# A change to a kernel

A Trainium2 kernel in Tile for eight cores. Each change is traced through the code before it is run; then its result is given, and at the end why.

## The inputs

From the reference program:

~~~python
kernel_name = 'mk_seq_postln_d1_jaxref_r8_4d3ddc'
~~~

The reference program's inputs, by name, type and shape, before any split over the cores:

~~~text
L0_attn_x: bfloat16 [16, 512, 128]
L0_attn_Wq: bfloat16 [128, 128]
L0_attn_Wk: bfloat16 [128, 128]
L0_attn_Wv: bfloat16 [128, 128]
L0_attn_Wo: bfloat16 [128, 128]
L0_attn_bo: bfloat16 [128]
L0_ffn_gamma: bfloat16 [128]
L0_ffn_beta: bfloat16 [128]
L0_ffn_Wg: bfloat16 [8, 128]
L0_ffn_W1: bfloat16 [8, 128, 512]
L0_ffn_b1: bfloat16 [8, 512]
L0_ffn_W2: bfloat16 [8, 512, 128]
L0_ffn_b2: bfloat16 [8, 128]
~~~

## The kernel

This version passes the check below.

~~~python
from contextlib import ExitStack
import ml_dtypes
import numpy as np
import concourse.bass as bass
import concourse.tile as tile
from concourse import mybir
from concourse.libnrt import (
    PhysicalAddress,
    get_dma_mask_from_physical,
    logical_to_physical_core_id,
)
BF = mybir.dt.bfloat16
F32 = mybir.dt.float32
ALU = mybir.AluOpType
ACT = mybir.ActivationFunctionType
AX = mybir.AxisListType
ET = mybir.EngineType
_N_CORES = 8
EPS = 1e-5
NB, S, D = 2, 512, 128
H, HD = 16, 8
E, F = 8, 512
def input_shard_spec():
    return {"L0_attn_x": (("core_a", "core_b", "hbm"), None, None)}
def _const_tables():
    p = np.arange(128)
    ident = np.eye(128, dtype=np.float32)
    maskv = (p[:, None] // 32 == np.arange(32)[None, :] // 8).astype(np.float32)
    tri = (np.arange(32)[None, :] >= p[:, None] % 32).astype(np.float32)
    maskk = np.repeat(((p[:, None] % 32) // 8 == np.arange(4)[None, :]), 32, axis=1).astype(np.float32)
    return np.concatenate([ident, maskk, maskv, tri], axis=1).astype(ml_dtypes.bfloat16)
UNITS = [[0]] + [[i, 16 - i] for i in range(1, 8)] + [[8]]
STEPS = [(kbs, pr) for kbs in UNITS for pr in range(2)]
SCALE = float(1.0 / np.sqrt(8.0))
def kernel(tc: tile.TileContext, ins: dict, outs: list) -> None:
    nc = tc.nc
    cbf_d = nc.inline_tensor(_const_tables(), name="cbf")
    with ExitStack() as ctx:
        _body(tc, nc, ctx, ins, outs[0], cbf_d)
def _body(tc, nc, ctx, ins, out, cbf_d):
    x = ins["L0_attn_x"]
    V, P, A, T = nc.vector, nc.gpsimd, nc.scalar, nc.tensor
    const = ctx.enter_context(tc.sbuf_pool(name="const", bufs=1))
    work = ctx.enter_context(tc.sbuf_pool(name="work", bufs=2))
    ptp = ctx.enter_context(tc.sbuf_pool(name="ptp", bufs=9))
    hp = ctx.enter_context(tc.sbuf_pool(name="hp", bufs=3))
    drp = ctx.enter_context(tc.tile_pool(name="drp", bufs=2, space=bass.MemoryType.DRAM))
    ps_m = ctx.enter_context(tc.psum_pool(name="ps_m", bufs=2))
    actx = ctx.enter_context(ExitStack())
    ps_sc = actx.enter_context(tc.psum_pool(name="ps_sc", bufs=2, reuse_waits="tile"))
    ps_nd = actx.enter_context(tc.psum_pool(name="ps_nd", bufs=1, reuse_waits="tile"))
    ctx.enter_context(tc.manual_schedule())
    x_sb = [const.tile([128, 4, D], BF, name=f"x_sb{b}") for b in range(NB)]
    cbf = const.tile([128, 320], BF, name="cbf_sb")
    wq = const.tile([128, 128], BF, name="wq")
    wk = const.tile([128, 128], BF, name="wk")
    wv = const.tile([128, 128], BF, name="wv")
    wo = const.tile([128, 128], BF, name="wo")
    nc.sync.dma_start(out=x_sb[0][:], in_=x[0].rearrange("(p t) d -> p t d", t=4))
    A.dma_start(out=cbf[:], in_=cbf_d[:])
    nc.sync.dma_start(out=wk[:], in_=ins["L0_attn_Wk"][:])
    A.dma_start(out=wq[:], in_=ins["L0_attn_Wq"][:])
    nc.sync.dma_start(out=wv[:], in_=ins["L0_attn_Wv"][:])
    nc.sync.dma_start(out=x_sb[1][:], in_=x[1].rearrange("(p t) d -> p t d", t=4))
    nc.sync.dma_start(out=wo[:], in_=ins["L0_attn_Wo"][:])
    ident = cbf[:, 0:128]
    maskk = cbf[:, 128:256].rearrange("p (j c) -> p j c", j=4)
    maskv = cbf[:, 256:288]
    tri = cbf[:, 288:320]
    dummy = const.tile([128, 512], BF, name="dummy")
    V.memset(dummy[:], 0.0)
    warm = const.tile([128, 1], F32, name="warm")
    V.memset(warm[:], 0.0)
    A.activation(warm[:], warm[:], ACT.Tanh)
    A.activation(warm[:], warm[:], ACT.Exp)
    nhalf = const.tile([128, 8], F32, name="nhalf")
    P.memset(nhalf[:], -0.5)
    bo_bc = const.tile([128, D], BF, name="bo_bc")
    P.dma_start(out=bo_bc[:], in_=ins["L0_attn_bo"][:].partition_broadcast(128))
    gam = const.tile([128, 1], BF, name="gam")
    bet = const.tile([128, 1], BF, name="bet")
    P.dma_start(out=gam[:], in_=ins["L0_ffn_gamma"][:].rearrange("(d o) -> d o", o=1))
    P.dma_start(out=bet[:], in_=ins["L0_ffn_beta"][:].rearrange("(d o) -> d o", o=1))
    wg = const.tile([8, 128], BF, name="wg")
    P.dma_start(out=wg[:], in_=ins["L0_ffn_Wg"][:])
    b1sb = const.tile([32, 128], BF, name="b1sb")
    P.dma_start(out=b1sb[:], in_=ins["L0_ffn_b1"].rearrange("e (c p) -> (e c) p", p=128))
    b2sb = const.tile([8, 128], BF, name="b2sb")
    P.dma_start(out=b2sb[:], in_=ins["L0_ffn_b2"][:])
    w1 = const.tile([128, E, F], BF, name="w1")
    w2 = const.tile([128, E, 4, D], BF, name="w2")
    for e in range(0, E, 2):
        nc.sync.dma_start(out=w1[:, e:e + 2, :], in_=ins["L0_ffn_W1"][e:e + 2].rearrange("e d f -> d e f"))
        nc.sync.dma_start(out=w2[:, e:e + 2], in_=ins["L0_ffn_W2"][e:e + 2].rearrange("e (c p) d -> p e c d", p=128))
    xb = [const.tile([128, 4, D], F32, name=f"xb{b}") for b in range(NB)]
    qt = [const.tile([128, S], BF, name=f"qt{b}") for b in range(NB)]
    xt = [const.tile([128, S], BF, name=f"xt{b}") for b in range(NB)]
    kbd = [const.tile([128, 16, 4, 32], BF, name=f"kbd{b}") for b in range(NB)]
    vbd = [const.tile([128, 16, 4, 32], BF, name=f"vbd{b}") for b in range(NB)]
    wgt = const.tile([128, 8], BF, name="wgt")
    b1t = const.tile([128, 32], F32, name="b1t")
    gt = [const.tile([128, 4, 8], F32, name=f"gt{b}") for b in range(NB)]
    x2 = [const.tile([128, 4, D], F32, name=f"x2{b}") for b in range(NB)]
    xnt = [const.tile([128, S], BF, name=f"xnt{b}") for b in range(NB)]
    acc = [const.tile([128, 4, D], F32, name=f"acc{b}") for b in range(NB)]
    attnT = [const.tile([128, 16, 32], BF, name=f"attnT{b}") for b in range(NB)]
    mine = [const.tile([128, 4, D], BF, name=f"mine{b}") for b in range(NB)]
    recv = [const.tile([128, _N_CORES, 4, D], BF, name=f"recv{b}") for b in range(NB)]
    def prep_small():
        t = ps_m.tile([128, 512], BF, name="misc")
        T.transpose(t[:, 0:8], wg[:], ident[0:8, 0:8])
        T.transpose(t[:, 8:40], b1sb[:], ident[0:32, 0:32])
        V.tensor_copy(out=wgt[:], in_=t[:, 0:8])
        V.tensor_copy(out=b1t[:], in_=t[:, 8:40])
    def prep_xt(b):
        t = ps_m.tile([128, 4, 128], BF, name="misc")
        for i in range(4):
            T.transpose(t[:, i], x_sb[b][:, i, :], ident)
        V.tensor_copy(out=xt[b][:].rearrange("d (p t) -> d t p", t=4), in_=t[:])
    kt = [const.tile([128, 16, 32], BF, name=f"kt{b}") for b in range(NB)]
    def evac(eng, o, i):
        if eng is A:
            A.copy(out=o, in_=i)
        else:
            eng.tensor_copy(out=o, in_=i)
    def prep_k(b, eng):
        t = ps_m.tile([128, 512], F32, name="misc")
        T.matmul(t[:], wk[:], xt[b][:], start=True, stop=True)
        evac(eng, kt[b][:].rearrange("p k c -> p (k c)"), t[:])
    def prep_kbd(b, k4, eng):
        eng.tensor_tensor(out=kbd[b][:, k4 * 4:k4 * 4 + 4], in0=kt[b][:, k4 * 4:k4 * 4 + 4].unsqueeze(2).to_broadcast([128, 4, 4, 32]),
                          in1=maskk.unsqueeze(1).to_broadcast([128, 4, 4, 32]), op=ALU.mult)
    def prep_q(b, eng):
        t = ps_m.tile([128, 512], F32, name="misc")
        T.matmul(t[:], wq[:], xt[b][:], start=True, stop=True)
        evac(eng, qt[b][:], t[:])
    def prep_v(b, k4):
        t = ps_m.tile([128, 512], F32, name="misc")
        for i in range(4):
            kb = k4 * 4 + i
            for j in range(4):
                T.matmul(t[32 * j:32 * j + 32, i * 128:(i + 1) * 128], xt[b][:, kb * 32:kb * 32 + 32], wv[:],
                         start=True, stop=True, skip_group_check=True)
        V.tensor_tensor(out=vbd[b][:, k4 * 4:k4 * 4 + 4].rearrange("p k g c -> p (k g) c"),
                        in0=t[:].rearrange("p (a c) -> p a c", c=32),
                        in1=maskv.unsqueeze(1).to_broadcast([128, 16, 32]), op=ALU.mult)
    sct, ptt, ndt = {}, {}, {}
    def wid(kbs):
        return sum(512 - 32 * kb for kb in kbs)
    def att_s(b, n):
        kbs, pr = STEPS[n]
        sc = ps_sc.tile([128, 2, 512], F32, name="sc")
        c0 = 0
        for kb in kbs:
            w = 512 - 32 * kb
            for gi in range(2):
                g = pr * 2 + gi
                T.matmul(sc[:, gi, c0:c0 + w], kbd[b][32 * g:32 * g + 32, kb].rearrange("p j c -> p (j c)"),
                         qt[b][32 * g:32 * g + 32, 32 * kb:512], start=True, stop=True)
            c0 += w
        pt = ptp.tile([128, 2, 512], BF, name="pt")
        A.activation(pt[:, :, 0:c0], sc[:, :, 0:c0], ACT.Exp, scale=SCALE)
        ptt[b, n] = pt
    def att_tri(b, n):
        kbs, pr = STEPS[n]
        pt = ptt[b, n]
        c0 = 0
        for kb in kbs:
            V.tensor_tensor(out=pt[:, :, c0:c0 + 32], in0=pt[:, :, c0:c0 + 32],
                            in1=tri.unsqueeze(1).to_broadcast([128, 2, 32]), op=ALU.mult)
            c0 += 512 - 32 * kb
    def att_pv(b, u):
        kbs = UNITS[u]
        pts = [ptt.pop((b, 2 * u + pr)) for pr in range(2)]
        if b not in ndt:
            ndt[b] = [ps_nd.tile([128, S], F32, name=f"nd{i}") for i in range(2)]
        if u and not (b == 0 and 3 <= u <= 6):
            for g in range(4):
                T.matmul(ndt[b][0][32 * g:32 * g + 32, 0:320], dummy[:, 0:32], dummy[:, 0:320], start=False, stop=False,
                         skip_group_check=True)
        c0 = 0
        for kb in kbs:
            w = 512 - 32 * kb
            for half in range(2):
                for g in range(4):
                    dn = half ^ (g // 2)
                    lhs = maskv if dn else vbd[b][:, kb, g, :]
                    T.matmul(ndt[b][dn][32 * g:32 * g + 32, 32 * kb:512], lhs, pts[g // 2][:, g % 2, c0:c0 + w],
                             start=kb == 0, stop=kb == 8, skip_group_check=True)
            c0 += w
    rect, att_t, scr = {}, {}, {}
    def att_norm(b):
        num, den = ndt[b]
        dt_ = work.tile([128, 16, 4, 8], F32, name="dent")
        rc = work.tile([128, 16, 4], F32, name="rc")
        rec = work.tile([128, S], F32, name="rec")
        at = work.tile([128, 16, 32], BF, name="at")
        scr[b] = drp.tile([128, S], BF, name="scr")
        V.transpose(dt_[:].rearrange("p k j d -> p (k j d)"), den[:])
        V.reciprocal(rc[:], dt_[:, :, :, 0])
        V.transpose(rec[:].rearrange("p (k j d) -> p k j d", j=4, d=8), rc[:].unsqueeze(3).to_broadcast([128, 16, 4, 8]))
        yield
        V.tensor_tensor(out=at[:].rearrange("p i q -> p q i"), in0=num[:].rearrange("p (q i) -> p q i", i=16),
                        in1=rec[:].rearrange("p (q i) -> p q i", i=16), op=ALU.mult)
        nc.sync.dma_start(out=scr[b][:], in_=at[:].rearrange("p i q -> p (i q)"))
        src = scr[b][:].rearrange("(h d) (q c) -> d q h c", d=8, c=32)
        for i in range(8):
            eng = P if i % 3 == 2 else nc.sync
            eng.dma_start(out=attnT[b][i::8], in_=src[i])
        yield
    xdone, accd = set(), set()
    def ffn_pre(b):
        pj = ps_m.tile([128, 4, D], F32, name="misc")
        av = attnT[b][:].rearrange("p h c -> p (h c)")
        for t in range(4):
            T.matmul(pj[:, t], av[:, t::4], wo[:], start=True, stop=True)
        z = work.tile([128, 4, D], F32, name="z")
        V.tensor_tensor(out=z[:], in0=pj[:], in1=xb[b][:], op=ALU.add)
        st = work.tile([128, 4, 6], F32, name="st")
        mv = work.tile([128, 4, 2], F32, name="mv")
        for i in range(4):
            V.bn_stats(st[:, i], z[:, i])
        yield
        for i in range(4):
            V.bn_aggr(mv[:, i], st[:, i])
        vv = work.tile([128, 2, 4], F32, name="vv")
        V.tensor_scalar(vv[:, 0], mv[:, :, 1], EPS, None, op0=ALU.add)
        V.tensor_scalar(vv[:, 1], mv[:, :, 1], 1.0 + EPS, EPS * EPS, op0=ALU.mult, op1=ALU.add)
        rr = work.tile([128, 2, 4], F32, name="rr")
        for k in (1, 0):
            P.tensor_tensor(out=rr[:, k], in0=vv[:, k], in1=nhalf[:, 0:4], op=ALU.pow)
        r1x2 = work.tile([128, 4], F32, name="r1x2")
        P.tensor_scalar(r1x2[:], rr[:, 0], 2.0, None, op0=ALU.mult)
        for i in range(4):
            P.tensor_scalar(x2[b][:, i], z[:, i], mv[:, i, 0:1], r1x2[:, i:i + 1], op0=ALU.subtract, op1=ALU.mult)
        yield
        yield
        xh = work.tile([128, 4, D], BF, name="xh")
        for i in range(4):
            V.tensor_scalar(xh[:, i], z[:, i], mv[:, i, 0:1], rr[:, 1, i:i + 1], op0=ALU.subtract, op1=ALU.mult)
        yield
        t = ps_m.tile([128, 512], BF, name="misc")
        for i in range(4):
            T.transpose(t[:, i * 128:(i + 1) * 128], xh[:, i, :], ident)
        V.tensor_scalar(xnt[b][:], t[:], gam[:], bet[:], op0=ALU.mult, op1=ALU.add)
        xdone.add(b)
        yield
        yield
        lg = ps_m.tile([128, 4, 8], F32, name="misc")
        for i in range(4):
            T.matmul(lg[:, i], xnt[b][:, i * 128:(i + 1) * 128], wgt[:], start=True, stop=True)
        lgs = work.tile([128, 4, 8], F32, name="lgs")
        V.tensor_copy(out=lgs[:], in_=lg[:])
        m8 = work.tile([128, 4, 8], F32, name="m8")
        for i in range(4):
            V.max(m8[:, i], lgs[:, i])
        ex = work.tile([128, 4, 8], F32, name="ex")
        V.tensor_tensor(out=ex[:], in0=lgs[:], in1=m8[:, :, 0:1].to_broadcast([128, 4, 8]), op=ALU.subtract)
        msk = work.tile([128, 4, 8], F32, name="msk")
        V.tensor_tensor(out=msk[:], in0=lgs[:], in1=m8[:, :, 1:2].to_broadcast([128, 4, 8]), op=ALU.is_ge)
        yield
        yield
        A.activation(ex[:], ex[:], ACT.Tanh, scale=0.5)
        yield
        V.tensor_scalar(ex[:], ex[:], -1.0, 1.0, op0=ALU.mult, op1=ALU.add)
        V.reciprocal(ex[:], ex[:])
        V.tensor_scalar(ex[:], ex[:], 2.0, -1.0, op0=ALU.mult, op1=ALU.add)
        zs = work.tile([128, 4], F32, name="zs")
        V.tensor_reduce(zs[:], ex[:], axis=AX.X, op=ALU.add)
        V.tensor_tensor(out=ex[:], in0=ex[:], in1=msk[:], op=ALU.mult)
        ts = work.tile([128, 4], F32, name="ts")
        V.tensor_reduce(ts[:], ex[:], axis=AX.X, op=ALU.add)
        V.scalar_tensor_tensor(ts[:], zs[:], 1e-9, ts[:], op0=ALU.mult, op1=ALU.add)
        V.reciprocal(ts[:], ts[:])
        V.tensor_tensor(out=gt[b][:], in0=ex[:], in1=ts[:].unsqueeze(2).to_broadcast([128, 4, 8]), op=ALU.mult)
        gtb = work.tile([128, 4, 8], BF, name="gtb")
        V.tensor_copy(out=gtb[:], in_=gt[b][:])
        yield
        yield
        t = ps_m.tile([128, 512], BF, name="misc")
        for i in range(4):
            T.transpose(t[0:8, i * 128:(i + 1) * 128], gtb[:, i, :], ident)
        gtt = work.tile([8, S], BF, name="gtt")
        V.tensor_copy(out=gtt[:], in_=t[0:8, :])
        yield
        yield
        t = ps_m.tile([128, 4, D], F32, name="misc")
        for i in range(4):
            T.matmul(t[:, i], gtt[:, i * 128:(i + 1) * 128], b2sb[:], start=True, stop=True)
        V.tensor_tensor(out=acc[b][:], in0=t[:], in1=x2[b][:], op=ALU.add)
        accd.add(b)
        yield
    htt = {}
    def moe_up(b, e, c):
        if c == 0:
            htt[b, e] = hp.tile([128, 4, S], BF, name="ht")
        ht = htt[b, e]
        hps = mpool[0].tile([128, 512], F32, name="hps")
        T.matmul(hps[:], w1[:, e, c * 128:(c + 1) * 128], xnt[b][:], start=True, stop=True)
        A.activation(ht[:, c], hps[:], ACT.Gelu_apprx_tanh, bias=b1t[:, e * 4 + c:e * 4 + c + 1])
    yt = {}
    def moe_down(b, e, i, late=False):
        ht = htt[b, e]
        if i == 0:
            yt[0] = mpool[1].tile([128, 4, D], F32, name="y")
        y = yt[0]
        for c in range(4):
            T.matmul(y[:, i], ht[:, c, i * 128:(i + 1) * 128], w2[:, e, c], start=c == 0, stop=c == 3)
        if late:
            combine(b, e, y, (i,))
        elif i == 3:
            pend.append((b, e, y, range(4)))
    pend = []
    def combine(b, e, y, ks):
        for k in ks:
            V.scalar_tensor_tensor(acc[b][:, k], y[:, k], gt[b][:, k, e:e + 1], acc[b][:, k], op0=ALU.mult, op1=ALU.add)
    def flush():
        while pend and pend[0][0] in accd:
            combine(*pend.pop(0))
    def warmup(n, cols):
        for _ in range(n):
            T.matmul(wps[0][:, 0:cols], dummy[:, 0:128], dummy[:, 0:cols], start=True, stop=True, skip_group_check=True)
    def final_ln(b, lo=0, hi=4):
        n = hi - lo
        st = work.tile([128, 4, 6], F32, name="stf")
        mv = work.tile([128, 4, 2], F32, name="mvf")
        for i in range(lo, hi):
            V.bn_stats(st[:, i], acc[b][:, i])
        yield
        for i in range(lo, hi):
            V.bn_aggr(mv[:, i], st[:, i])
        v3 = work.tile([128, 4], F32, name="v3")
        V.tensor_scalar(v3[:, 0:n], mv[:, lo:hi, 1], EPS, None, op0=ALU.add)
        r3 = work.tile([128, 4], F32, name="r3")
        P.tensor_tensor(out=r3[:, 0:n], in0=v3[:, 0:n], in1=nhalf[:, 0:n], op=ALU.pow)
        yield
        yield
        yield
        for i in range(lo, hi):
            V.tensor_scalar(mine[b][:, i], acc[b][:, i], mv[:, i, 0:1], r3[:, i - lo:i - lo + 1], op0=ALU.subtract, op1=ALU.mult)
        yield
    def send(cc, b):
        recv_sem = cc.sems[b]
        for arm in tc.SwitchCoreId(engines=[ET.Pool, ET.SP], n=128):
            rank = arm.logical % 8
            root = logical_to_physical_core_id(arm.logical - rank, arm.node_id_4)
            ra = PhysicalAddress.from_phys(root, node_id=arm.node_id_4)
            if rank != 0:
                mask = get_dma_mask_from_physical(arm.pa.phys, root)
                cc.remote_dma(recv[b][:, rank], mine[b][:], remote_sem=recv_sem, pid=ra.pnc,
                              routing_id=ra.rid, dma_engine_mask=mask)
            else:
                if b == 0:
                    cc.wait_entry_barrier(synchronizes=[recv[0][:], recv[1][:]])
                o = out.rearrange("(r b) (p t) d -> b p r (t d)", b=NB, t=4)[b]
                nc.sync.dma_start(out=o[:, 0], in_=mine[b][:].rearrange("p t d -> p (t d)"))
                total = 0
                for r in range(1, 8):
                    src = logical_to_physical_core_id(arm.logical + r, arm.node_id_4)
                    total += bin(get_dma_mask_from_physical(src, root)).count("1")
                cc.wait_inc(recv_sem, total, acquire=[recv[b][:]])
                nc.sync.dma_start(out=o[:, 1:8], in_=recv[b][:, 1:8].rearrange("p r t d -> p r (t d)"))
    mpool = []
    order = [0, 3, 1, 2]
    def prep1():
        prep_small()
        yield
        prep_xt(1)
        yield
        prep_k(1, V)
        yield
        prep_q(1, V)
        for k4 in order:
            prep_kbd(1, k4, P)
        yield
        for k4 in order:
            yield from until(lambda: cur[0][1] % 2 == 1)
            prep_v(1, k4)
            yield
    def until(f):
        while not f():
            yield
    cur = [None]
    ndt[0] = [ps_nd.tile([128, S], F32, name=f"nd{i}") for i in range(2)]
    wps = [ndt[0][0]]
    warmup(6, 512)
    prep_xt(0)
    warmup(1, 512)
    tk = ps_m.tile([128, 16, 32], F32, name="misc")
    tkf = tk[:].rearrange("p k c -> p (k c)")
    T.matmul(tkf, wk[:], xt[0][:], start=True, stop=True)
    V.tensor_tensor(out=kbd[0][:, 0:4], in0=tk[:, 0:4].unsqueeze(2).to_broadcast([128, 4, 4, 32]),
                    in1=maskk.unsqueeze(1).to_broadcast([128, 4, 4, 32]), op=ALU.mult)
    prep_q(0, A)
    A.copy(out=kt[0][:].rearrange("p k c -> p (k c)"), in_=tkf)
    warmup(2, 512)
    for k4 in order[1:]:
        prep_kbd(0, k4, P)
    for b in range(NB):
        P.tensor_tensor(out=xb[b][:], in0=x_sb[b][:], in1=bo_bc[:].unsqueeze(1).to_broadcast([128, 4, D]), op=ALU.add)
    jobs = []
    def tick():
        for q in list(jobs):
            while q:
                try:
                    next(q[0])
                    break
                except StopIteration:
                    q.pop(0)
            if not q:
                jobs.remove(q)
    def idle(n):
        for _ in range(n):
            yield
    seq = [(b, n) for b in range(NB) for n in range(18)]
    vat = {0: 0, 3: 3, 5: 1, 7: 2}
    for idx, (b, n) in enumerate(seq):
        att_s(b, n)
        if b == 0 and n in vat:
            prep_v(0, vat[n])
        cur[0] = (b, n)
        if (b, n) == (0, 6):
            jobs.append([prep1()])
        tick()
        if idx:
            att_tri(*seq[idx - 1])
        if n % 2 == 1 and idx > 1:
            pb, pn = seq[idx - 2]
            if (b, n) not in ((1, 3), (1, 5)):
                att_pv(pb, pn // 2)
        if (b, n) == (1, 1):
            jobs.append([att_norm(0), idle(8), ffn_pre(0)])
        if b == 1 and n in (5, 6):
            att_pv(1, n - 5)
    att_tri(*seq[-1])
    att_pv(1, 8)
    for _ in att_norm(1):
        pass
    while 0 not in xdone:
        tick()
    actx.close()
    mpool.append(ctx.enter_context(tc.psum_pool(name="ps_h", bufs=4, reuse_waits="tile")))
    mpool.append(ctx.enter_context(tc.psum_pool(name="ps_y", bufs=2, reuse_waits="tile")))
    ups = [(b, e, c) for b in range(NB) for e in range(E) for c in range(4)]
    for _ in range(6):
        moe_up(*ups.pop(0))
        tick()
    jobs.append([idle(6), ffn_pre(1)])
    def moe(k):
        b, e, i = k // 32, (k // 4) % 8, k % 4
        if ups:
            moe_up(*ups.pop(0))
        if i == 0:
            while len(pend) > 1:
                flush()
                if len(pend) > 1:
                    tick()
        moe_down(b, e, i, late=k >= 60)
        flush()
        if k == 34:
            jobs.append([final_ln(0)])
        tick()
        flush()
    for k in range(56):
        moe(k)
    with tc.collective(replica_groups=[list(range(8))], shared_outs=[recv[0][:], recv[1][:]], sems=2) as cc:
        send(cc, 0)
        for k in range(56, 64):
            moe(k)
        for _ in final_ln(1):
            pass
        send(cc, 1)
~~~

## The check

Each version is built for the chip and then run in the instruction-level simulator with its race detector on. The run must end, and the outputs must be finite and agree with the reference within bounds. A version can fail by a data race, a semaphore race, a deadlock, NaN or inf, wrong values, a read of memory that it has not written, or a refusal by the build. The simulator fills memory that was never written with NaN and refuses most reads of bytes that still belong to an earlier tile. Tile gives a tile its slot at its first write; tiles of one tag take their slots in the order in which the code first writes them, while other ready work may be reordered; a deadlock over slots is found when the kernel is built.

## Change 1, to the kernel above

~~~diff
--- before.py
+++ after.py
@@ -43,7 +43,7 @@
     const = ctx.enter_context(tc.sbuf_pool(name="const", bufs=1))
     work = ctx.enter_context(tc.sbuf_pool(name="work", bufs=2))
     ptp = ctx.enter_context(tc.sbuf_pool(name="ptp", bufs=9))
-    hp = ctx.enter_context(tc.sbuf_pool(name="hp", bufs=3))
+    hp = ctx.enter_context(tc.sbuf_pool(name="hp", bufs=5))
     drp = ctx.enter_context(tc.tile_pool(name="drp", bufs=2, space=bass.MemoryType.DRAM))
     ps_m = ctx.enter_context(tc.psum_pool(name="ps_m", bufs=2))
     actx = ctx.enter_context(ExitStack())
@@ -419,6 +419,8 @@
         if b == 0 and n in vat:
             prep_v(0, vat[n])
         cur[0] = (b, n)
+        if b == 0 and n in (1, 2):
+            warmup(2, 512)
         if (b, n) == (0, 6):
             jobs.append([prep1()])
         tick()
@@ -442,13 +444,13 @@
     mpool.append(ctx.enter_context(tc.psum_pool(name="ps_h", bufs=4, reuse_waits="tile")))
     mpool.append(ctx.enter_context(tc.psum_pool(name="ps_y", bufs=2, reuse_waits="tile")))
     ups = [(b, e, c) for b in range(NB) for e in range(E) for c in range(4)]
-    for _ in range(6):
+    for _ in range(13):
         moe_up(*ups.pop(0))
         tick()
     jobs.append([idle(6), ffn_pre(1)])
     def moe(k):
         b, e, i = k // 32, (k // 4) % 8, k % 4
-        if ups:
+        while ups and 64 - len(ups) - k < max(3, 13 - k // 5):
             moe_up(*ups.pop(0))
         if i == 0:
             while len(pend) > 1:
~~~

### Trace

1. The diff, hunk by hunk.
   - `hp` goes from 3 to 5 buffers. The tag is `ht`, `[128, 4, 512]` BF, 4096 bytes per partition.
   - `warmup(2, 512)` is added at b=0, n=1 and 2. It writes `wps[0]`, which is `ndt[0][0]`, one PSUM bank, from `dummy`.
   - The up-front `moe_up` loop goes from 6 to 13 trips, each with a `tick()`. It touches `hps`, `ht`, and the progress of `jobs`.
   - In `moe(k)`, `if ups` (one up per call) becomes `while ups and 64 - len(ups) - k < max(3, 13 - k // 5)`. This sets how many `ht` chunks exist before `moe_down`.

2. Space for `hp`. Growth is 2 × 4096 = 8 KiB, giving 20 KiB. The big residents are `recv` 16, `w1` and `w2` 16, `kbd` and `vbd` 16, `ptp` 18, other const about 27 and `work` about 25 KiB. The sum is near 140 KiB, against the roughly 208 KiB usable that the Trainium skill's SBUF page gives. This closes.

3. Does the added warmup destroy accumulated sums in `ndt[0][0]`? The first `att_pv` for b=0 needs `n % 2 == 1 and idx > 1`, so it comes at n=3 with `seq[1]`, u=0. Its kb=0 matmuls use `start=kb == 0` over columns 0:512 in all four quadrants of both tiles. Warmups at n=1 and 2 precede this on the tensor queue. The PSUM page says matmuls start and complete in program order, and `start` clears the bits and overwrites. `dummy` was filled by `V.memset(dummy[:], 0.0)` and already feeds earlier warmups. No other engine reads `ndt[0][0]` before `att_norm(0)`. This closes.

4. The 13 up-front calls. `ups` has 2 × 8 × 4 = 64 entries, so 13 calls cover chunks 0 to 12: expert tiles 0, 1, 2 and chunk 0 of tile 3. Four `ht` tiles fit five slots. `xnt[0]` is written, since `while 0 not in xdone: tick()` ran first. `hps` rotates over four banks, each freed by its Gelu, which waits for no `moe_down` while slots remain.

5. Slots later on. Let U = 64 − len(ups) and L = max(3, 13 − k//5). At k=0, 13 − 0 < 13 is false and U stays 13. At k=1, 12 < 13 and U = 14. At k=3, U=16; at k=4, U=17, opening tile 4 in the fifth slot. At k=5 to 9, L=12 and U ends at 21, opening tile 5 in tile 0's slot. Tile 0's last reader is k=3, already issued. No slot cycle appears.

6. Is `xnt[1]` written before chunk 32 is issued? With L=9 at k=20..24, U reaches 33 at k=24. `jobs.append([idle(6), ffn_pre(1)])` takes six idle ticks, then the fifth segment performs the `xnt` write and `xdone.add(b)`: tick 11, at or before k=10. It closes with room. The `y` side still has `while len(pend) > 1: flush()` ticking until `accd` holds the batch.

7. Does every `moe_down` find its four chunks? At i=0, k=4m, it reads `ht[:, c, 0:128]` for c in 0..3, so U ≥ 4m + 4 is required, hence a lead of at least 4. The floor in `max(3, ...)` is 3. Middle trips: at k=39, L=6 and U=45. k=40: L=5, U=45; k=44: U=49, needs 48. k=45: L=4, U=49; k=48: U=52, needs 52, exactly enough. k=49: U=53. k=50: L = max(3, 13−10) = 3; 53−50 = 3 is not less than 3, so U=53. k=51: 2 < 3, U=54. k=52: 54−52 = 2 < 3, U=55, then 3 stops the loop.

8. At k=52, b=1, e=5, i=0, 56 chunks are needed and chunks 0 to 54 exist. Chunk 55 is c=3 of `htt[1, 5]`. The tile exists, because c=0 to 2 were written, so `T.matmul(y[:, i], ht[:, c, ...], ...)` with c=3 is emitted on bytes with no preceding writer under this tile. The slot is tile 13 mod 5 = 3, last filled by tile 8, `htt[1, 0]`. The c=3 Gelu is issued only at k=53, so a dependency tracker can order it only after the read. The bytes are another tile's data on every schedule.

9. Remaining places. k=56: U=59, needs 60; k=60: U=63, needs 64. Both repeat the fault. In the old code U = 7 + k, always enough.

10. Weighing. Space, warmup, slot rotation and `xnt[1]` close. The lead of 3 at k=52 is certain and comes first: a matmul reads `ht[:, 3, 0:128]` before its tile's write. The check refuses most reads of an earlier tile's bytes, so wrong sums would likely be only a second consequence. The forecast is a failure by stale read.

Verdict before the run: it reads memory that it has not written, or goes out of bounds (chance of passing: 3 in 100).

### Result

The version read memory that it had not written, or went out of bounds.

~~~text
concourse.bass_interp.WorkerFailure: Worker process crashed during simulation: 1 (exit code 1), 2 (exit code 1), 3 (exit code 1), 4 (exit code 1), 5 (exit code 1), 6 (exit code 1), 7 (exit code 1), 8 (exit code 1)
Worker 1 raised RuntimeError: Attempt to read data for sbuf tensor ht_1649 (id: 143) accessed memory that's potentially conflicting with
- ht_1435 (line 296, id: 134)
(The other workers' errors are in this exception's `raised`, and on stderr.)
~~~

## Trying a fix

Steps 7 to 9 found this fault. Worker 1's ht_1649 is likely htt[1, 5], read at k=52 without chunk 55, and ht_1435 (line 296, id: 134) likely htt[1, 0] in that slot. A lead floor of 4 also covers k=56 and k=60.

~~~diff
--- before.py
+++ after.py
@@ -451,5 +451,5 @@
     def moe(k):
         b, e, i = k // 32, (k // 4) % 8, k % 4
-        while ups and 64 - len(ups) - k < max(3, 13 - k // 5):
+        while ups and 64 - len(ups) - k < max(4, 13 - k // 5):
             moe_up(*ups.pop(0))
         if i == 0:
~~~

The loop now leaves U at least k + 4 or 64, so k=52, 56 and 60 find 56, 60 and 64 chunks. The largest lead stays 13, which five ht slots hold, and no space is added. The last up moves to k=60, inside the collective, where its arms name only Pool and SP. A second fault hidden by the first remains possible but unlikely. Chance of passing: 94 in 100.

The patched version passed the check.

The run passed, so the patch cures the fault: each `i == 0` call now finds its four chunks issued, and k=56 and k=60 are mended by the same floor. It gives up only the change's lead of 3 from k=50. The extra warmups and fifth buffer stay, though no run tested them alone. No other place needs mending. The patched version was not run on a chip.

## Why change 1 failed

The rule comes from the code: `moe_down` at `i == 0` reads all four chunks of `htt[b, e]`, so 4m + 4 chunks must be out at k = 4m. The passing kernel was protected by six chunks up front and `if ups` adding one per call: 7 + k until all 64 are out. A chip would be harmed too: by the code's order, the matmul takes leftover bytes and gives wrong sums (not run).

The trace in hindsight. The forecast of the trace was right, and step 8 decided it, resting on step 7's count. The recount bears out both, as well as step 6's tick 11 at or before k = 10.

Step 2 has two false figures. "other const about 27" is 30,776 bytes, about 30 KiB; "`work` about 25 KiB" is 20,896 bytes, about 20.4 KiB. They nearly cancel, and the total "near 140 KiB" stands at about 136.5.

The result settles that the build accepted the space and slots. Step 9's repeats at k = 56 and k = 60 were not reached; the patched version has neither. No deciding step rested on left-out lines.

To carry over. When a change replaces a fixed producer schedule with a lead that shrinks over the loop, compare the lead at each call that first reads a tile with what that call reads, here four chunks at `i == 0`, and recount the last trips as well as the first.
